# A change to a kernel

A Trainium2 kernel in raw Bass. Each change is traced through the code before it is run; then its result is given, and at the end why.

## The inputs

From the reference program:

~~~python
kernel_name = 'mk_adaln_ffn_d1_seqx_r2_4e4282'
~~~

The reference program's inputs, by name, type and shape:

~~~text
x: float32 [8, 512, 512]
cond_256: float32 [8, 128]
L0_cond_q_right: float32 [4, 128]
L0_cond_spectral_gate: float32 [1, 1, 1, 128]
L0_ffn_gate_w: float32 [8, 512]
L0_ffn_w1: float32 [8, 512, 512]
L0_ffn_w2: float32 [8, 512, 512]
~~~

## The kernel

This version passes the check below. Parts that the changes do not touch are left out, as marked.

~~~python
import numpy as np
from contextlib import ExitStack
import concourse.bass as bass
from concourse import mybir
FP32 = mybir.dt.float32
F32R = mybir.dt.float32r
FP16 = mybir.dt.float16
U32 = mybir.dt.uint32
I32 = mybir.dt.int32
ALU = mybir.AluOpType
ACT = mybir.ActivationFunctionType
AX = mybir.AxisListType
P = 128
B, T_SEQ, D = 8, 512, 512
N = B * T_SEQ
NT = N // P
E, F = 8, 512
CAP = N // E
C4 = D // P
F4 = F // P
S4 = CAP // P
LAST = E - 1
TG = 512
NG = N // TG
TPG = TG // P
CHUNKS = ((0, 8), (8, 16), (16, 24), (24, 32))
GW = 32
XRING = 4
KV, KA = 4, 3
KT = KV + KA
ROUNDS = 7
TC = P // E
NR = NT + 1
ZW = 3 * E
UNASSIGNED = 16.0
SPARE = CAP
EARLY = 7 * N // 8
NEPS = 1e-8
THRESHOLD = 0.9
KEY_ULP = 2.0 ** -23
ABOVE = 2.0 ** -24 * (1 + 2.0 ** -20)
G8, G9 = 2.0 ** -8, 2.0 ** -9
WIDTH, WIDTH1 = 0.25, 0.125
BINS = ([(0.0, 0.0 - G9)] + [(31 * k * G8, 31 * k * G8 - G9) for k in range(1, 8)]
        + [(1.25, 1.5 - G9), (447 * G8, 447 * G8 - G9), (2.25, 682 * G8), (745 * G8, 745 * G8 - G9), (3.375, 3.75 - G9),
           (4.375, 1228 * G8), (5.375, 1493 * G8), (6.375, 1755 * G8), (7.375, 2015 * G8), (8.5, 8.5 - WIDTH)])
TL = len(BINS) - 1
SPLIT = 1.25
NL = TL * E
def table(*columns):
    spans, at = {}, 0
    for name, width in columns:
        spans[name] = (at, at + width)
        at += width
    return spans, at
CF, NCF = table(("ident", P))
CG, NCG = table(("sel", E), ("slot", S4), ("start", KT), ("need", KT), ("step", ROUNDS * KT), ("offset", ROUNDS * KT),
                ("tops", NL))
CA, NCA = table(("same", P), ("ones", P), ("levels", NL))
CH, NCH = table(("iota", CAP), ("chunks", P), ("lower", P), ("diff", P), ("shift", P), ("nwrap", P), ("wrap", P),
                ("rowbase", 2))
QA, QB, QG = 13, 29, 45
QS = QG + E * C4
NQ = QS + 32
SA = [[1, -1, -1, -1], [1, 1, -1, 1], [1, 1, 1, -1], [1, -1, 1, 1]]
SB = [[1, 1, 1, 1], [-1, 1, -1, 1], [-1, 1, 1, -1], [-1, -1, 1, 1]]
def build(nc, xt_d, x_d, small_d, w1_d, w2_d, cf_d, cg_d, ca_d, ch_d, out_d):
    probs_d = nc.dram_tensor("probs_scratch", (N * ZW, 1), FP32, kind="Internal").ap()
    ctx = ExitStack()
    with ctx:
        ctx.enter_context(nc.allow_low_precision(reason="counts up to 256 are exact in float16"))
        def sb(name, shape, dt=FP32):
            return ctx.enter_context(nc.sbuf_tensor(name, shape, dt))
        def sem(name):
            return ctx.enter_context(nc.semaphore(name))
# ... lines 76 to 120 left out
        after = [sb(f"after{i}", [P, 2, CAP], FP16) for i in range(2)]
# ... lines 122 to 134 left out
        w2l = [sb(f"w2l{i}", [P, F4, D], F32R) for i in range(2)]
        xg = [sb("xg", [P, S4, D])[:, :, :], region[:, 0:S4 * D].rearrange("p (s d) -> p s d", s=S4)]
        xh = sb("xh", [P, C4, CAP], F32R)
        xl = sb("xl", [P, C4, CAP], F32R)
        hf = sb("hf", [P, 2, CAP])
        hh = sb("hh", [P, F4, CAP], F32R)
# ... lines 141 to 143 left out
        warm = sb("warm", [P, 1])
        ahead = xg[0][:, 0, :].bitcast(FP16)[:, 0:2 * TPG * 2 * E * (E - 1)].rearrange("p (b t e k) -> p b t e k", b=2, e=E, k=E - 1)
        mass = xg[0][:, 1, 0:TPG * 2 * E * (E - 1)].rearrange("p (t e k) -> p t e k", e=E, k=E - 1)
        lev = [sb("lev", [P, TPG * 2, NL], FP16)[:, :, :],
               xg[0][:, 2:4, :].rearrange("p s d -> p (s d)").bitcast(FP16)[:, 0:TPG * 2 * NL].rearrange("p (t l) -> p t l", l=NL)]
        parts = hf[:, :, 0:P]
        diag = ysb[:, :, :].rearrange("p s d -> p (s d)").rearrange("p (q c) -> p q c", c=P)
        bank = [ctx.enter_context(nc.psum_tensor(f"bank{i}", [P, 512], FP32)) for i in range(8)]
        xbank, hbank, ybank = bank[0:2], bank[2:4], bank[4:6]
        vbank = bank[6][:, 0:S4 * NR].rearrange("p (s r) -> p s r", r=NR)
        x0bank = lambda s: bank[(0, 1, 4, 5)[s]][:, :].rearrange("p (c n) -> p c n", c=C4)
        pbank, lbank, rbank, nbank = bank[1:3], [bank[0], bank[3]], bank[4:6], bank[7]
        fbank, kbank, cbank, obank, dbank = [bank[i] for i in (0, 3, 4, 5)], bank[6], bank[1:3], bank[3], bank[7]
        HALF = CAP // 2
        halved = lambda a, n: a[:, 2 * (n % 2):2 * (n % 2) + 2, HALF * (n // 2):HALF * (n // 2 + 1)]
        tiled = lambda a, e, n: halved(a, n) if e == 0 else a[:, n, :]
        paired = lambda a, e: a.rearrange("p (f n) -> p f n", f=2) if e == 0 else a
        starts_of = lambda n, e0, e1: (obank[:, 0:2 * (e1 - e0)] if n == 0 else
                                       dbank[:, 512 - 2 * (e1 - e0):512]).rearrange("p (e m) -> p e m", m=2)
        small_in, cf_in, cg_in, ca_in, ch_in = (sem(n) for n in ("small_in", "cf_in", "cg_in", "ca_in", "ch_in"))
        xt_in = [sem(f"xt_in{i}") for i in range(XRING)]
        w1_in = [sem(f"w1_in{i}") for i in range(2)]
        w2_in = sem("w2_in")
        out_base, probs_out = sem("out_base"), sem("probs_out")
        squares, roots = sem("squares"), sem("roots")
        rot_ready, diag_ready, fold_mm = sem("rot_ready"), sem("diag_ready"), sem("fold_mm")
# ... lines 170 to 179 left out
        after_ready, v_mm, gath_ready, slots_ready = (sem(n) for n in ("after_ready", "v_mm", "gath_ready", "slots_ready"))
        xg_in = [[sem(f"xg_in{b}{i}") for i in range(S4)] for b in range(2)]
        score_in = [sem(f"score_in{i}") for i in range(2)]
        xt_mm, x_hi, x_lo = sem("xt_mm"), sem("x_hi"), sem("x_lo")
        w1_term, w1_rot, w1_hi, w1_lo = sem("w1_term"), sem("w1_rot"), sem("w1_hi"), sem("w1_lo")
        w2_hi, w2_lo = sem("w2_hi"), sem("w2_lo")
# ... lines 186 to 190 left out
        def _(sp):
            sp.dma_start(small[:, :], small_d).then_inc(small_in, 16)
            def load_x(g):
                if g >= XRING:
                    sp.wait_ge(parts_mm, g - XRING + 1)
                sp.dma_start(xt[:, g % XRING], xt_d[g]).then_inc(xt_in[g % XRING], 16)
            def load_w1(e):
                if e >= 2:
                    sp.wait_ge(w1_rot, C4 * (e - 1))
                sp.dma_start(w1raw[:, e % 2], w1_d[e]).then_inc(w1_in[e % 2], 16)
            def load_w2(e):
                if e >= 1:
                    sp.wait_ge(w2_lo, e)
                if e == 1:
                    sp.wait_ge(xt_mm, S4)
                sp.dma_start(w2raw[:, :, :], w2_d[e]).then_inc(w2_in, 16)
            load_x(0)
            sp.dma_start(cf[:, :], cf_d).then_inc(cf_in, 16)
            load_x(1)
            sp.dma_start(ca[:, :], ca_d).then_inc(ca_in, 16)
            for g in range(2, NG):
                load_x(g)
            sp.dma_start(cg[:, :], cg_d).then_inc(cg_in, 16)
            sp.dma_start(ch[:, :], ch_d).then_inc(ch_in, 16)
            load_w1(0)
            load_w1(1)
            load_w2(0)
            sp.dma_start(out_d[0:EARLY, :], x_d[0:EARLY, :]).then_inc(out_base, 16)
            sp.wait_ge(prob_ready, len(CHUNKS))
            sp.dma_start(probs_d.rearrange("(p n) o -> p (n o)", p=P),
                         probs[:, :, :].rearrange("p t e -> p (t e)")).then_inc(probs_out, 16)
            sp.wait_ge(score_in[0], 16 * S4)
            sp.dma_start(out_d[EARLY:N, :], x_d[EARLY:N, :]).then_inc(out_base, 16)
            sp.dma_start(out_d[N:N + SPARE, :], x_d[0:SPARE, :]).then_inc(out_base, 16)
            for e in range(1, E):
                load_w2(e)
                if e + 1 < E:
                    load_w1(e + 1)
            for s in range(S4):
                sp.wait_ge(added[s], 16 * E)
        @block.gpsimd
        def _(pool):
            nc.gpsimd.memset(after[0][:, 0, :], 0.0).then_inc(blank_ready, 1)
            def gather_x(e):
                pool.wait_ge(gath_ready, e + 1)
                if e >= 2:
                    pool.wait_ge(xt_mm, C4 * (e - 1))
                for s in range(S4):
                    pool.indirect_dma_start(xg[e % 2][:, s, :], None, x_d,
                                            bass.IndirectOffsetOnAxis(gath[:, e, s:s + 1], 0)).then_inc(xg_in[e % 2][s], 16)
            def gather_scores(e):
                pool.wait_ge(slots_ready, e + 1)
                if e >= 2:
                    pool.wait_ge(y_ev, S4 * (e - 1))
                for s in range(S4):
                    pool.indirect_dma_start(score[:, e % 2, s:s + 1], None, probs_d,
                                            bass.IndirectOffsetOnAxis(pidx[:, e, s:s + 1], 0)).then_inc(score_in[e % 2], 16)
            def scatter(e, s):
                if 1 <= e < LAST and s == 0:
                    for k in range(S4):
                        pool.wait_ge(added[k], 16 * e)
                pool.wait_ge(y_ev, S4 * e + s + 1)
                pool.indirect_dma_start(out_d, bass.IndirectOffsetOnAxis(scat[:, e, s:s + 1], 0), ysb[:, s, :], None,
                                        compute_op=ALU.add if e < LAST else ALU.bypass).then_inc(added[s], 16)
            def gather_sums():
                pool.wait_ge(xt_mm, C4 * LAST)
                for k in range(S4):
                    pool.wait_ge(added[k], 16 * LAST)
                for s in range(S4):
                    pool.indirect_dma_start(xg[E % 2][:, s, :], None, out_d,
                                            bass.IndirectOffsetOnAxis(scat[:, LAST, s:s + 1], 0)).then_inc(xg_in[E % 2][s], 16)
            gather_x(0)
            gather_x(1)
            pool.wait_ge(probs_out, 16)
            gather_scores(0)
            for e in range(E):
                if e == LAST:
                    gather_sums()
                if e + 2 < E:
                    gather_x(e + 2)
                if e == 0:
                    pool.wait_ge(out_base, 48)
                for s in range(S4):
                    scatter(e, s)
                if e + 1 < E:
                    gather_scores(e + 1)
        @block.scalar
        def _(act):
            act.wait_ge(squares, 1)
            nc.scalar.activation(nrm[:, 4:6], nrm[:, 2:4], ACT.Sqrt).then_inc(roots, 1)
            def w1_first(e, j):
                if j == 0:
                    act.wait_ge(w1_in[e % 2], 16 * (e // 2 + 1))
                    act.wait_ge(w1_lo, C4 * e)
                nc.scalar.activation(w1rot[:, j, :], w1raw[:, e % 2, 0, :], ACT.Copy, scale=rot[:, j, 0:1]).then_inc(w1_term, 1)
            def w1_high(e, j):
                act.wait_ge(w1_rot, C4 * e + j + 1)
                if e >= 2:
                    act.wait_ge(h_mm, F4 * (e - 1))
                nc.scalar.activation(w1h[e % 2][:, j, :], w1rot[:, j, :], ACT.Copy).then_inc(w1_hi, 1)
            def w2_high(e):
                act.wait_ge(w2_in, 16 * (e + 1))
                if e >= 2:
                    act.wait_ge(y_mm, S4 * (e - 1))
                nc.scalar.activation(w2h[e % 2][:, :, :], w2raw[:, :, :], ACT.Copy).then_inc(w2_hi, 1)
            def x_high(e, j):
                act.wait_ge(xt_mm, C4 * e + j + 1)
                nc.scalar.activation(xh[:, j, :], xbank[j % 2][:, :], ACT.Copy).then_inc(x_hi, 1)
            def x_high0(s):
                act.wait_ge(xt_mm, s + 1)
                nc.scalar.activation(xh[:, :, s * P:(s + 1) * P], x0bank(s), ACT.Copy).then_inc(x_hi, 1)
            def hidden(e, f):
                n = F4 * e + f
                act.wait_ge(h_mm, n + 1)
                if n >= 2:
                    act.wait_ge(h_lo, n - 1)
                nc.scalar.activation(hf[:, n % 2, :], hbank[n % 2][:, :], ACT.Gelu).then_inc(h_act, 1)
                act.wait_ge(h_act, n + 1)
                if e >= 1:
                    act.wait_ge(y_mm, S4 * e)
                nc.scalar.activation(tiled(hh, e, f), paired(hf[:, n % 2, :], e), ACT.Copy).then_inc(h_hi, 1)
            def y_out(e, s):
                n = S4 * e + s
                act.wait_ge(y_mm, n + 1)
                if s == 0:
                    act.wait_ge(score_in[e % 2], 16 * S4 * (e // 2 + 1))
                if e >= 1:
                    act.wait_ge(added[s], 16 * e)
                nc.scalar.activation(ysb[:, s, :], ybank[n % 2][:, :], ACT.Copy,
                                     scale=score[:, e % 2, s:s + 1]).then_inc(y_ev, 1)
            nc.scalar.activation(warm[:, :], small[:, 0:1], ACT.Exp)
            def diagonal(j):
                if j == 0:
                    act.wait_ge(rot_ready, 1)
                    act.wait_ge(cf_in, 16)
                for i in range(C4):
                    last = nc.scalar.activation(diag[:, j * C4 + i, :], cfv("ident"), ACT.Copy, scale=rot[:, j, i:i + 1])
                last.then_inc(diag_ready, 1)
            def part_out(g):
                act.wait_ge(parts_mm, g + 1)
                if g >= 2:
                    act.wait_ge(logits_mm, g - 1)
                nc.scalar.activation(parts[:, g % 2, :], pbank[g % 2][:, 0:P], ACT.Copy).then_inc(parts_ev, 1)
            def exp(c):
                act.wait_ge(centred, c + 1)
                nc.scalar.activation(cent[:, c % 2], cent[:, c % 2], ACT.Exp).then_inc(exped, 1)
            def w1_folded(j):
                act.wait_ge(fold_mm, j + 1)
                nc.scalar.activation(w1rot[:, j, :], fbank[j][:, :], ACT.Copy).then_inc(w1_rot, 1)
            def rows_out(n, e0, e1):
                act.wait_ge(rows_mm, n + 1)
                w = e1 - e0
                nc.scalar.activation(rows[:, e0:e1, :, 0:NT],
                                     dbank[:, 0:2 * w * NT].rearrange("p (e m t) -> p e m t", m=2, t=NT),
                                     ACT.Copy).then_inc(rows_ready, 1)
                if n == 1:
                    nc.scalar.activation(begin[:, e0:e1], starts_of(n, e0, e1), ACT.Copy).then_inc(begin_ready, 1)
            g = 0
            for c, (_, hi) in enumerate(CHUNKS):
# ... lines 350 to 355 left out
            for r in range(ROUNDS):
                act.wait_ge(thr_ready, r + 1)
                if r >= 2:
                    act.wait_ge(cnt_mm, r - 1)
                for k in range(KV, KT):
                    last = nc.scalar.activation(hits[:, k, :], keys[:, :], ACT.Sign, bias=thr[:, r % 2, k:k + 1],
                                                accum_out=cnt[:, r % 2, k:k + 1])
                last.then_inc(cnt_a, 1)
                if r % 2 == 1:
                    w1_folded(r // 2)
                elif r >= 2:
                    w1_high(0, r // 2 - 1)
            w1_folded(3)
            w1_high(0, 3)
            rows_out(0, 0, 2)
            w2_high(0)
            nc.scalar.activation(warm[:, :], cfv("ident")[:, 0:1], ACT.Gelu)
            x_high0(0)
            x_high0(1)
            rows_out(1, 2, E)
            x_high0(2)
            w1_first(1, 0)
            for e in range(E):
                more = e + 1 < E
                hidden(e, 0)
                if e == 0:
                    x_high0(3)
                if more:
                    w1_first(e + 1, 1)
                hidden(e, 1)
                if more:
                    w1_high(e + 1, 0)
                hidden(e, 2)
                if more:
                    w1_high(e + 1, 1)
                    w1_first(e + 1, 2)
                hidden(e, 3)
                if more:
                    x_high(e + 1, 0)
                    x_high(e + 1, 1)
                    w1_first(e + 1, 3)
                    w1_high(e + 1, 2)
                    y_out(e, 0)
# ... lines 399 to 404 left out
                    if e + 2 < E:
                        w1_first(e + 2, 0)
                    y_out(e, 3)
        @block.vector
        def _(dve):
            steps = [0]
            def then(ins):
                steps[0] += 1
                ins.then_inc(dve_step, 1)
                dve.wait_ge(dve_step, steps[0])
            def rotate_w1(e, j):
                dst = w1rot[:, j, :]
                dve.wait_ge(w1_term, C4 * (e - 1) + j + 1)
                for i in range(1, C4):
                    ins = nc.vector.scalar_tensor_tensor(dst, w1raw[:, e % 2, i, :], rot[:, j, i:i + 1], dst,
                                                         ALU.mult, ALU.add)
                    if i < C4 - 1:
                        then(ins)
                ins.then_inc(w1_rot, 1)
            def w1_low(e, j0, j1):
                dve.wait_ge(w1_hi, C4 * e + j1)
                nc.vector.tensor_tensor(w1l[e % 2][:, j0:j1, :], w1rot[:, j0:j1, :], w1h[e % 2][:, j0:j1, :].bitcast(FP32),
                                        ALU.subtract).then_inc(w1_lo, j1 - j0)
            def w2_low(e):
                dve.wait_ge(w2_hi, e + 1)
                nc.vector.tensor_tensor(w2l[e % 2][:, :, :], w2raw[:, :, :], w2h[e % 2][:, :, :].bitcast(FP32),
                                        ALU.subtract).then_inc(w2_lo, 1)
            def x_low(e, j):
                dve.wait_ge(x_hi, C4 * e + j + 1)
                nc.vector.tensor_tensor(xl[:, j, :], xbank[j % 2][:, :], xh[:, j, :].bitcast(FP32),
                                        ALU.subtract).then_inc(x_lo, 1)
            def x_low0(s):
                dve.wait_ge(x_hi, s + 1)
                nc.vector.tensor_tensor(xl[:, :, s * P:(s + 1) * P], x0bank(s), xh[:, :, s * P:(s + 1) * P].bitcast(FP32),
                                        ALU.subtract).then_inc(x_lo, 1)
            def h_low(e, f):
                n = F4 * e + f
                dve.wait_ge(h_hi, n + 1)
                nc.vector.tensor_tensor(tiled(hl, e, f), paired(hf[:, n % 2, :], e), tiled(hh, e, f).bitcast(FP32),
                                        ALU.subtract).then_inc(h_lo, 1)
            def slots_after(e):
                if e < 2:
                    dve.wait_ge(off_mm, 1)
                    first = starts_of(0, 0, 2)[:, e]
                else:
                    dve.wait_ge(begin_ready, 1)
                    dve.wait_ge(v_mm, e - 1)
                    first = begin[:, e]
                for m in range(2):
                    last = nc.vector.tensor_scalar(after[e % 2][:, m, :], chv("iota"), first[:, m:m + 1], None, ALU.is_ge)
                last.then_inc(after_ready, 1)
            def slot_tables(e):
                dve.wait_ge(v_mm, e + 1)
                then(nc.vector.tensor_tensor(before_slot[:, :, :], vbank[:, :, 0:NT],
                                             cgv("slot").unsqueeze(2).to_broadcast([P, S4, NT]), ALU.is_le))
                then(nc.vector.tensor_reduce(tabg[:, :], before_slot[:, :, :], AX.X, ALU.add))
                nc.vector.tensor_tensor(gath[:, e, :], tabg[:, :], vbank[:, :, NT], ALU.add).then_inc(gath_ready, 1)
                then(nc.vector.tensor_tensor(tabf[:, :], tabg[:, :], vbank[:, :, NT], ALU.add))
                then(nc.vector.tensor_scalar(tabg[:, :], tabf[:, :], float(N - 1), None, ALU.min))
                nc.vector.tensor_scalar(pidx[:, e, :], tabg[:, :], float(ZW), float(e), ALU.mult, ALU.add)
                then(nc.vector.scalar_tensor_tensor(tabx[:, :], tabf[:, :], float(N), cgv("slot"), ALU.is_ge, ALU.mult))
                nc.vector.tensor_tensor(scat[:, e, :], tabf[:, :], tabx[:, :], ALU.add).then_inc(slots_ready, 1)
            def count_tokens(e0, e1, edges=tb):
                w = e1 - e0
                flat = lambda x: x[:, e0:e1].rearrange("p e m t -> p (e m t)")
                for m, op in enumerate((ALU.is_lt, ALU.is_equal)):
                    ins = nc.vector.tensor_tensor(mask[:, e0:e1, m, :], key[:, :, e0:e1].rearrange("p t e -> p e t"),
                                                  edges[:, e0:e1].unsqueeze(2).to_broadcast([P, w, NT]), op)
                then(ins)
                nc.vector.tensor_tensor_scan(flat(incl), seg[:, 0:w * 2 * NT], flat(mask), 0.0, ALU.mult,
                                             ALU.add).then_inc(incl_ready, 1)
# ... lines 476 to 501 left out
            def windows(c, first):
                a = probs[:, CHUNKS[c][0]:CHUNKS[c][1], first:first + E]
                return bass.AP(a.tensor, a.offset, [a.ap[0], a.ap[1], [1, E], [1, E - 1]])
            def centre(c):
                b = c % 2
                logits = lbank[b][:, 0:TPG * 2 * GW].rearrange("p (t x) -> p t x", x=GW)[:, :, 0:E]
                dve.wait_ge(logits_mm, 2 * (c + 1))
                then(nc.vector.tensor_reduce(rmax[:, b], logits, AX.X, ALU.max))
                nc.vector.tensor_tensor(cent[:, b], logits, rmax[:, b].unsqueeze(2).to_broadcast([P, TPG * 2, E]),
                                        ALU.subtract).then_inc(centred, 1)
            def assign(c):
                b, w, sl = c % 2, TPG * 2, slice(*CHUNKS[c])
# ... lines 514 to 544 left out
            def close_keys(c):
                sl = slice(*CHUNKS[c])
                nc.vector.tensor_tensor(key[:, sl], key[:, sl], left[:, :, :], ALU.max).then_inc(key_ready, 1)
                dve.wait_ge(key_ready, c + 1)
# ... lines 549 to 567 left out
            for r in range(ROUNDS):
# ... lines 569 to 571 left out
                for k in range(KV):
                    last = nc.vector.tensor_scalar(hits[:, k, :], keys[:, :], thr[:, now, k:k + 1], None, ALU.is_ge, ALU.add,
                                                   accum_out=cnt[:, now, k:k + 1])
                last.then_inc(cnt_v, 1)
                if r == 0:
                    nc.vector.tensor_scalar(scale[:, 1:2], scale[:, 0:1], 3.0, -0.5, ALU.add, ALU.mult)
# ... lines 578 to 581 left out
                if r + 1 < ROUNDS:
                    nc.vector.tensor_tensor(nxt[:, :], base[:, now, :], table("offset", r + 1), ALU.add)
                else:
                    nc.vector.tensor_scalar(edge[:, 0:1], base[:, now, 0:1], scale[:, 1:2], top[:, 0:1], ALU.mult, ALU.add)
                dve.wait_ge(cnt_mm, r + 1)
                then(nc.vector.scalar_tensor_tensor(passed[:, :], cbank[now][:, 0:KT], 0.0, cgv("need"), ALU.add,
                                                    ALU.is_ge, accum_out=best[:, :]))
                if r + 1 < ROUNDS:
                    nc.vector.scalar_tensor_tensor(thr[:, new, :], table("step", r), best[:, :], nxt[:, :], ALU.mult,
                                                   ALU.add).then_inc(thr_ready, 1)
                    dve.wait_ge(thr_ready, r + 2)
                else:
                    nc.vector.scalar_tensor_tensor(edge[:, 1:2], scale[:, 2:3], best[:, :], edge[:, 0:1],
                                                   ALU.mult, ALU.add).then_inc(base_ready, 1)
            w1_low(0, 0, 1)
            dve.wait_ge(tb_mm, 1)
            dve.wait_ge(ch_in, 16)
            count_tokens(0, 2, kbank)
            nc.vector.tensor_copy(tb[:, :], kbank[:, 0:E])
            nc.vector.tensor_copy(rows[:, :, :, NT], chv("rowbase").unsqueeze(1).to_broadcast([P, E, 2])).then_inc(rows_ready, 1)
            slots_after(0)
            w1_low(0, 1, 2)
            slot_tables(0)
            slots_after(1)
            w1_low(0, 2, 3)
            slot_tables(1)
            w1_low(0, 3, C4)
            count_tokens(2, E)
            x_low0(0)
            x_low0(1)
            x_low0(2)
            slots_after(2)
            w2_low(0)
            for e in range(E):
                more, later = e + 1 < E, e + 2 < E
                if e >= 1:
                    w2_low(e)
                if e >= 1 and more:
                    rotate_w1(e + 1, 0)
                if e >= 1 and later:
                    slots_after(e + 2)
                h_low(e, 0)
                if e == 0:
                    x_low0(3)
                    slot_tables(2)
                    rotate_w1(1, 0)
                elif more:
                    rotate_w1(e + 1, 1)
                h_low(e, 1)
                if e == 0:
                    rotate_w1(1, 1)
                elif later:
                    slot_tables(e + 2)
                h_low(e, 2)
                if more:
                    rotate_w1(e + 1, 2)
                h_low(e, 3)
                if more:
                    x_low(e + 1, 0)
                    x_low(e + 1, 1)
                if more:
                    rotate_w1(e + 1, 3)
# ... lines 644 to 647 left out
            def y_sum(s):
                n = S4 * LAST + s
                dve.wait_ge(y_mm, n + 1)
                if s == 0:
                    dve.wait_ge(score_in[LAST % 2], 16 * S4 * (LAST // 2 + 1))
                dve.wait_ge(added[s], 16 * LAST)
                dve.wait_ge(xg_in[E % 2][s], 16 * (E // 2 + 1))
                nc.vector.scalar_tensor_tensor(ysb[:, s, :], ybank[n % 2][:, :], score[:, LAST % 2, s:s + 1], xg[E % 2][:, s, :],
                                               ALU.mult, ALU.add).then_inc(y_ev, 1)
            for s in range(S4):
                y_sum(s)
        @block.tensor
        def _(pe):
            ident = cfv("ident")
            def slot_rows(e):
                pe.wait_ge(after_ready, e + 1)
                pe.wait_ge(rows_ready, 2 if e < 2 else 3)
                if e >= 1:
                    pe.wait_ge(slots_ready, e)
                for s in range(S4):
                    for m in range(2):
                        last = nc.tensor.matmul(vbank[:, s, :], after[e % 2][:, m, s * P:(s + 1) * P], rows[:, e, m, :],
                                                start=(m == 0), stop=(m == 1))
                last.then_inc(v_mm, 1)
            def transpose_x(e, chunks):
                for s in range(S4):
                    pe.wait_ge(xg_in[e % 2][s], 16 * (e // 2 + 1))
                for j in chunks:
                    if e >= 1 and C4 * e + j >= C4 + 2:
                        pe.wait_ge(x_lo, C4 * e + j - 1)
                    elif e == 1:
                        pe.wait_ge(x_lo, C4)
                    for s in range(S4):
                        last = nc.tensor.transpose(xbank[j % 2][:, s * P:(s + 1) * P], xg[e % 2][:, s, j * P:(j + 1) * P], ident)
                    last.then_inc(xt_mm, 1)
            def transpose_x0(s):
                pe.wait_ge(xg_in[0][s], 16)
                for j in range(C4):
                    last = nc.tensor.transpose(x0bank(s)[:, j, :], xg[0][:, s, j * P:(j + 1) * P], ident)
                last.then_inc(xt_mm, 1)
            def keep_clock(n, spare, blank=None):
                at, row = (cav("ones"), chv("iota")) if blank is None else (blank[:, 0:P], blank)
                for _ in range(n):
                    nc.tensor.matmul(spare[:, :], at, row, start=True, stop=True)
            def split_product(dst, ah, al, bh, bl, first, last):
                nc.tensor.matmul(dst, ah, bh, start=first, stop=False)
                nc.tensor.matmul(dst, ah, bl, start=False, stop=False)
                return nc.tensor.matmul(dst, al, bh, start=False, stop=last)
            def layer1(e, f):
                if f == 0:
                    pe.wait_ge(w1_lo, C4 * (e + 1))
                n = F4 * e + f
                if n >= 2:
                    pe.wait_ge(h_act, n - 1)
                fs = slice(f * P, (f + 1) * P)
                dst = hbank[n % 2][:, :]
                for j in range(C4):
                    if f == 0:
                        pe.wait_ge(x_hi, C4 * e + j + 1)
                    nc.tensor.matmul(dst, w1h[e % 2][:, j, fs], xh[:, j, :], start=(j == 0), stop=False)
                    nc.tensor.matmul(dst, w1l[e % 2][:, j, fs], xh[:, j, :], start=False, stop=False)
                for j in range(C4):
                    if f == 0:
                        pe.wait_ge(x_lo, C4 * e + j + 1)
                    last = nc.tensor.matmul(dst, w1h[e % 2][:, j, fs], xl[:, j, :], start=False, stop=(j == C4 - 1))
                last.then_inc(h_mm, 1)
            def layer1_half(n):
                if n == 0:
                    pe.wait_ge(w1_lo, C4)
                if n % 2 == 0:
                    pe.wait_ge(x_hi, S4 // 2 * (1 + n // 2))
                if n >= 2:
                    pe.wait_ge(h_act, n - 1)
                ns = slice(HALF * (n // 2), HALF * (n // 2 + 1))
                for i in range(2):
                    f = 2 * (n % 2) + i
                    fs = slice(f * P, (f + 1) * P)
                    dst = hbank[n % 2][:, i * HALF:(i + 1) * HALF]
                    for j in range(C4):
                        nc.tensor.matmul(dst, w1h[0][:, j, fs], xh[:, j, ns], start=(j == 0), stop=False)
                        nc.tensor.matmul(dst, w1l[0][:, j, fs], xh[:, j, ns], start=False, stop=False)
                    if n % 2 == 0 and i == 0:
                        pe.wait_ge(x_lo, S4 // 2 * (1 + n // 2))
                    for j in range(C4):
                        last = nc.tensor.matmul(dst, w1h[0][:, j, fs], xl[:, j, ns], start=False, stop=(j == C4 - 1))
                last.then_inc(h_mm, 1)
            def layer2(e, s):
                if s == 0:
                    pe.wait_ge(w2_lo, e + 1)
                n = S4 * e + s
                if n >= 2:
                    pe.wait_ge(y_ev, n - 1)
                ss = slice(s * P, (s + 1) * P)
                for f in range(F4):
                    if e == 0:
                        if f == 0:
                            pe.wait_ge(h_lo, 2 if s < 2 else F4)
                    elif s == 0:
                        pe.wait_ge(h_lo, F4 * e + f + 1)
                    last = split_product(ybank[n % 2][:, :], hh[:, f, ss], hl[:, f, ss],
                                         w2h[e % 2][:, f, :], w2l[e % 2][:, f, :], f == 0, f == F4 - 1)
                last.then_inc(y_mm, 1)
            def gate(g):
                pe.wait_ge(xt_in[g % XRING], 16 * (g // XRING + 1))
                if g >= 2:
                    pe.wait_ge(parts_ev, g - 1)
                for j in range(C4):
                    for u in range(TPG):
                        last = nc.tensor.matmul(pbank[g % 2][u * GW:(u + 1) * GW, 0:P], gfold[:, j, :],
                                                xt[:, g % XRING, j, u * P:(u + 1) * P], start=(j == 0), stop=(j == C4 - 1))
                last.then_inc(parts_mm, 1)
            def logits_by_token(g):
                c = g // 2
                if c >= 2 and g % 2 == 0:
                    pe.wait_ge(centred, c - 1)
                pe.wait_ge(parts_ev, g + 1)
                at = g % 2 * P
                nc.tensor.transpose(lbank[c % 2][:, at:at + P], parts[:, g % 2, :], ident).then_inc(logits_mm, 1)
            def count_ahead(c):
                pe.wait_ge(ahead_ready, c + 1)
                for k in range(E - 1):
                    last = nc.tensor.matmul(rbank[c % 2][:, 0:TPG * 2 * E], cav("same"), ahead[:, c % 2, :, :, k],
                                            start=(k == 0), stop=(k == E - 2))
                last.then_inc(rank_mm, 1)
            def count_levels(c):
                pe.wait_ge(lev_ready, c + 1)
                for t in range(TPG * 2):
                    last = nc.tensor.matmul(nbank[:, 0:NL], cav("ones"), lev[c % 2][:, t, :],
                                            start=(c == 0 and t == 0), stop=(c == len(CHUNKS) - 1 and t == TPG * 2 - 1))
                last.then_inc(lev_mm, 1)
            def fold(j, i):
                term = nc.tensor.matmul(fbank[j][:, :], diag[:, j * C4 + i, :], w1raw[:, 0, i, :],
                                        start=(i == 0), stop=(i == C4 - 1))
                if i == C4 - 1:
                    term.then_inc(fold_mm, 1)
            def folds(q0, q1):
                for q in range(q0, q1):
                    fold(q // C4, q % C4)
# ... lines 786 to 815 left out
            def turn_keys(h):
                pe.wait_ge(key_ready, 2 * (h + 1))
                return nc.tensor.transpose(kbank[:, h * P:(h + 1) * P],
                                           key[:, h * TC:(h + 1) * TC, :].rearrange("p t e -> p (t e)"), ident)
# ... lines 820 to 832 left out
            keep_clock(5, nbank)
            def count_before(n, e0, e1):
                pe.wait_ge(incl_ready, n + 1)
                w = e1 - e0
                starts_out = starts_of(n, e0, e1)
                ends = incl[:, e0:e1, :, NT - 1]
                nc.tensor.matmul(starts_out, chv("lower"), ends, start=True, stop=False)
                nc.tensor.matmul(starts_out[:, :, 1], cav("ones"), ends[:, :, 0], start=False, stop=True).then_inc(off_mm, 1)
                steps_out = dbank[:, 0:2 * w * NT].rearrange("p (e m t) -> p e m t", m=2, t=NT)
                ends = incl[:, e0:e1, :, NT - 1:NT].to_broadcast([P, w, 2, NT])
                nc.tensor.matmul(steps_out, chv("diff"), incl[:, e0:e1], start=True, stop=False)
                nc.tensor.matmul(steps_out, chv("shift"), ends, start=False, stop=False)
                nc.tensor.matmul(steps_out[:, :, 1, :], chv("nwrap"), incl[:, e0:e1, 0, :], start=False, stop=False)
                nc.tensor.matmul(steps_out[:, :, 1, :], chv("wrap"), ends[:, :, 0, :],
                                 start=False, stop=True).then_inc(rows_mm, 1)
            pe.wait_ge(w1_rot, C4)
            count_before(0, 0, 2)
            keep_clock(2, cbank[1])
            slot_rows(0)
            keep_clock(9, cbank[1])
            slot_rows(1)
            keep_clock(8, cbank[1])
            transpose_x0(0)
            keep_clock(3, cbank[1])
            transpose_x0(1)
            count_before(1, 2, E)
            transpose_x0(2)
            for e in range(E):
                if e == 0:
                    layer1_half(0)
                    transpose_x0(3)
                    slot_rows(2)
                    layer1_half(1)
                    layer1_half(2)
                    layer1_half(3)
                else:
                    layer1(e, 0)
                    layer1(e, 1)
                    if e + 2 < E:
                        slot_rows(e + 2)
                    layer1(e, 2)
                    layer1(e, 3)
# ... lines 875 to 879 left out
                if e + 1 < E:
                    transpose_x(e + 1, (2, 3))
                for s in range(2 if e == 0 else 1, S4):
                    layer2(e, s)
def shape_constants():
# ... lines 885 to 919 left out
def kernel(x, cond_256, L0_cond_q_right, L0_cond_spectral_gate, L0_ffn_gate_w, L0_ffn_w1, L0_ffn_w2):
# ... lines 921 to 936 left out
    for name, a in (("xt", xt), ("x", rows), ("small", small), ("w1", w1), ("w2", w2), ("cf", cf), ("cg", cg), ("ca", ca), ("ch", ch)):
        arrays[f"in_{name}"] = a
        aps.append(nc.dram_tensor(f"in_{name}", a.shape, mybir.dt.from_np(a.dtype), kind="ExternalInput").ap())
    out = nc.dram_tensor("out", (N + SPARE, D), FP32, kind="ExternalOutput").ap()
# ... lines 941 to 944 left out
~~~

## The check

Each version is built for the chip and then run in the instruction-level simulator with its race detector on. The run must end, and the outputs must be finite and agree with the reference within bounds. A version can fail by a data race, a semaphore race, a deadlock, NaN or inf, wrong values, a read of memory that it has not written, or a refusal by the build. The simulator fills memory that was never written with NaN and refuses most reads of bytes that still belong to an earlier tile.

## Change 1, to the kernel above

~~~diff
--- before.py
+++ after.py
@@ -34,7 +34,6 @@
 ZW = 3 * E
 UNASSIGNED = 16.0
 SPARE = CAP
-EARLY = 7 * N // 8
 NEPS = 1e-8
 THRESHOLD = 0.9
 KEY_ULP = 2.0 ** -23
@@ -46,6 +45,9 @@
            (4.375, 1228 * G8), (5.375, 1493 * G8), (6.375, 1755 * G8), (7.375, 2015 * G8), (8.5, 8.5 - WIDTH)])
 TL = len(BINS) - 1
 SPLIT = 1.25
+X0_PARTS = ((slice(0, C4),), (slice(0, 2), slice(2, C4)), (slice(0, C4),), (slice(0, C4),))
+X0_DONE = ((1,), (2, 3), (4,), (5,))
+X0 = X0_DONE[-1][-1]
 NL = TL * E
 def table(*columns):
     spans, at = {}, 0
@@ -202,7 +204,7 @@
                 if e >= 1:
                     sp.wait_ge(w2_lo, e)
                 if e == 1:
-                    sp.wait_ge(xt_mm, S4)
+                    sp.wait_ge(xt_mm, X0)
                 sp.dma_start(w2raw[:, :, :], w2_d[e]).then_inc(w2_in, 16)
             load_x(0)
             sp.dma_start(cf[:, :], cf_d).then_inc(cf_in, 16)
@@ -213,15 +215,15 @@
             sp.dma_start(cg[:, :], cg_d).then_inc(cg_in, 16)
             sp.dma_start(ch[:, :], ch_d).then_inc(ch_in, 16)
             load_w1(0)
-            load_w1(1)
             load_w2(0)
-            sp.dma_start(out_d[0:EARLY, :], x_d[0:EARLY, :]).then_inc(out_base, 16)
+            sp.dma_start(out_d[0:N, :], x_d[0:N, :]).then_inc(out_base, 16)
+            sp.dma_start(out_d[N:N + SPARE, :], x_d[0:SPARE, :]).then_inc(out_base, 16)
             sp.wait_ge(prob_ready, len(CHUNKS))
             sp.dma_start(probs_d.rearrange("(p n) o -> p (n o)", p=P),
                          probs[:, :, :].rearrange("p t e -> p (t e)")).then_inc(probs_out, 16)
-            sp.wait_ge(score_in[0], 16 * S4)
-            sp.dma_start(out_d[EARLY:N, :], x_d[EARLY:N, :]).then_inc(out_base, 16)
-            sp.dma_start(out_d[N:N + SPARE, :], x_d[0:SPARE, :]).then_inc(out_base, 16)
+            for s in range(S4):
+                sp.wait_ge(xg_in[0][s], 16)
+            load_w1(1)
             for e in range(1, E):
                 load_w2(e)
                 if e + 1 < E:
@@ -234,7 +236,7 @@
             def gather_x(e):
                 pool.wait_ge(gath_ready, e + 1)
                 if e >= 2:
-                    pool.wait_ge(xt_mm, C4 * (e - 1))
+                    pool.wait_ge(xt_mm, X0 + C4 * (e - 2))
                 for s in range(S4):
                     pool.indirect_dma_start(xg[e % 2][:, s, :], None, x_d,
                                             bass.IndirectOffsetOnAxis(gath[:, e, s:s + 1], 0)).then_inc(xg_in[e % 2][s], 16)
@@ -253,7 +255,7 @@
                 pool.indirect_dma_start(out_d, bass.IndirectOffsetOnAxis(scat[:, e, s:s + 1], 0), ysb[:, s, :], None,
                                         compute_op=ALU.add if e < LAST else ALU.bypass).then_inc(added[s], 16)
             def gather_sums():
-                pool.wait_ge(xt_mm, C4 * LAST)
+                pool.wait_ge(xt_mm, X0 + C4 * (LAST - 1))
                 for k in range(S4):
                     pool.wait_ge(added[k], 16 * LAST)
                 for s in range(S4):
@@ -269,7 +271,7 @@
                 if e + 2 < E:
                     gather_x(e + 2)
                 if e == 0:
-                    pool.wait_ge(out_base, 48)
+                    pool.wait_ge(out_base, 32)
                 for s in range(S4):
                     scatter(e, s)
                 if e + 1 < E:
@@ -294,11 +296,12 @@
                     act.wait_ge(y_mm, S4 * (e - 1))
                 nc.scalar.activation(w2h[e % 2][:, :, :], w2raw[:, :, :], ACT.Copy).then_inc(w2_hi, 1)
             def x_high(e, j):
-                act.wait_ge(xt_mm, C4 * e + j + 1)
+                act.wait_ge(xt_mm, X0 + C4 * (e - 1) + j + 1)
                 nc.scalar.activation(xh[:, j, :], xbank[j % 2][:, :], ACT.Copy).then_inc(x_hi, 1)
             def x_high0(s):
-                act.wait_ge(xt_mm, s + 1)
-                nc.scalar.activation(xh[:, :, s * P:(s + 1) * P], x0bank(s), ACT.Copy).then_inc(x_hi, 1)
+                for done, js in zip(X0_DONE[s], X0_PARTS[s]):
+                    act.wait_ge(xt_mm, done)
+                    nc.scalar.activation(xh[:, js, s * P:(s + 1) * P], x0bank(s)[:, js], ACT.Copy).then_inc(x_hi, 1)
             def hidden(e, f):
                 n = F4 * e + f
                 act.wait_ge(h_mm, n + 1)
@@ -430,11 +433,11 @@
                 nc.vector.tensor_tensor(w2l[e % 2][:, :, :], w2raw[:, :, :], w2h[e % 2][:, :, :].bitcast(FP32),
                                         ALU.subtract).then_inc(w2_lo, 1)
             def x_low(e, j):
-                dve.wait_ge(x_hi, C4 * e + j + 1)
+                dve.wait_ge(x_hi, X0 + C4 * (e - 1) + j + 1)
                 nc.vector.tensor_tensor(xl[:, j, :], xbank[j % 2][:, :], xh[:, j, :].bitcast(FP32),
                                         ALU.subtract).then_inc(x_lo, 1)
             def x_low0(s):
-                dve.wait_ge(x_hi, s + 1)
+                dve.wait_ge(x_hi, X0_DONE[s][-1])
                 nc.vector.tensor_tensor(xl[:, :, s * P:(s + 1) * P], x0bank(s), xh[:, :, s * P:(s + 1) * P].bitcast(FP32),
                                         ALU.subtract).then_inc(x_lo, 1)
             def h_low(e, f):
@@ -682,9 +685,10 @@
                     last.then_inc(xt_mm, 1)
             def transpose_x0(s):
                 pe.wait_ge(xg_in[0][s], 16)
-                for j in range(C4):
-                    last = nc.tensor.transpose(x0bank(s)[:, j, :], xg[0][:, s, j * P:(j + 1) * P], ident)
-                last.then_inc(xt_mm, 1)
+                for js in X0_PARTS[s]:
+                    for j in range(C4)[js]:
+                        last = nc.tensor.transpose(x0bank(s)[:, j, :], xg[0][:, s, j * P:(j + 1) * P], ident)
+                    last.then_inc(xt_mm, 1)
             def keep_clock(n, spare, blank=None):
                 at, row = (cav("ones"), chv("iota")) if blank is None else (blank[:, 0:P], blank)
                 for _ in range(n):
@@ -703,7 +707,7 @@
                 dst = hbank[n % 2][:, :]
                 for j in range(C4):
                     if f == 0:
-                        pe.wait_ge(x_hi, C4 * e + j + 1)
+                        pe.wait_ge(x_hi, X0 + C4 * (e - 1) + j + 1)
                     nc.tensor.matmul(dst, w1h[e % 2][:, j, fs], xh[:, j, :], start=(j == 0), stop=False)
                     nc.tensor.matmul(dst, w1l[e % 2][:, j, fs], xh[:, j, :], start=False, stop=False)
                 for j in range(C4):
@@ -714,8 +718,10 @@
             def layer1_half(n):
                 if n == 0:
                     pe.wait_ge(w1_lo, C4)
-                if n % 2 == 0:
-                    pe.wait_ge(x_hi, S4 // 2 * (1 + n // 2))
+                if n == 0:
+                    pe.wait_ge(x_hi, X0_DONE[1][0])
+                if n == 2:
+                    pe.wait_ge(x_hi, X0)
                 if n >= 2:
                     pe.wait_ge(h_act, n - 1)
                 ns = slice(HALF * (n // 2), HALF * (n // 2 + 1))
@@ -724,6 +730,8 @@
                     fs = slice(f * P, (f + 1) * P)
                     dst = hbank[n % 2][:, i * HALF:(i + 1) * HALF]
                     for j in range(C4):
+                        if n == 0 and i == 0 and j == 2:
+                            pe.wait_ge(x_hi, X0_DONE[1][1])
                         nc.tensor.matmul(dst, w1h[0][:, j, fs], xh[:, j, ns], start=(j == 0), stop=False)
                         nc.tensor.matmul(dst, w1l[0][:, j, fs], xh[:, j, ns], start=False, stop=False)
                     if n % 2 == 0 and i == 0:
~~~

### Trace

1. The diff, hunk by hunk.
- Constants: `EARLY` goes. `X0_PARTS`, `X0_DONE = ((1,), (2, 3), (4,), (5,))` and `X0 = 5` are added.
- `load_w2`: for e = 1 the `xt_mm` wait changes from 4 to 5.
- SP order: `out_d[0:N]` and the spare rows are copied in two DMAs before the probs store. The `score_in[0]` wait goes. `load_w1(1)` moves behind waits on `xg_in[0][s]`.
- `gather_x`, `gather_sums`: the `xt_mm` waits become `X0 + C4*(e-2)` and `X0 + C4*(LAST-1)`.
- Pool: the `out_base` wait changes from 48 to 32.
- `x_high`: shifted `xt_mm` wait. `x_high0`: one copy per part, from `x0bank(s)[:, js]` into `xh`.
- `x_low`, `x_low0`: shifted `x_hi` waits.
- `transpose_x0`: one `xt_mm` increment per part.
- `layer1`, `layer1_half`: shifted `x_hi` waits, and a new wait at n = 0, i = 0, j = 2.

2. Semaphore counts for expert 0.
`transpose_x0(0)` takes `xt_mm` to 1. `transpose_x0(1)` takes it to 2 after j = 0, 1 and to 3 after j = 2, 3. Slots 2 and 3 give 4 and 5.
`x_hi` follows the same sequence: 1, then 2 and 3, then 4, then 5.
`x_lo` still gets one increment per `x_low0`, so it ends at 4 after expert 0. The unchanged `x_lo` waits in `transpose_x`, `layer1` and `layer1_half` keep their meaning.

3. Later experts: is every shifted wait off by exactly the one extra increment?
Transpose (e, j) brings `xt_mm` to 5 + 4(e−1) + j + 1.
- `x_high(1,0)` waits 6, `x_high(4,2)` waits 20, `x_high(7,3)` waits 33. Each equals the count after that transpose.
- `x_low` and `layer1` use the same formula on `x_hi`, and it matches.
- `gather_x(2)` waits 5, which is all transposes out of `xg[0]`. `gather_x(7)` waits 25, the end of expert 5, the earlier user of `xg[1]`.
- `gather_sums` waits 29, the end of expert 6, the last reader of `xg[0]`.
- `load_w2(1)` waits 5, the end of expert 0's transposes as before.
Lines 875 to 879 and 399 to 404 are left out and are not guessed at. The printed counts agree.

4. `layer1_half`: does a matmul read `xh` before it is copied?
For n = 0, `ns` is 0:256, which is slots 0 and 1.
`x_hi >= 2` covers slot 0 whole and slot 1 for j = 0, 1. Before j = 2 the line `pe.wait_ge(x_hi, X0_DONE[1][1])` waits for 3, which covers j = 2, 3.
n = 1 follows on PE behind those waits. n = 2 reads slots 2 and 3 and waits `x_hi >= 5`.
The `xl` reads wait `x_lo >= 2` and `>= 4`. `x_low0(1)` waits `x_hi >= 3`, so both ScalarE copies of `bank[1]` are complete before VectorE reads it. The SBUF side is ordered.

5. SP reordering: a cycle, or a lost wait?
`load_w1(1)` now waits for `xg_in[0][s] >= 16`. `gather_x(0)` needs `gath_ready >= 1`, from `slot_tables(0)`. That needs `v_mm`, `after_ready` and `rows_ready`, and none of the printed lines on that path waits for `w1_in[1]`.
The first wait on `w1_in[1]` is `w1_first(1, 0)`, placed after `x_high0(2)`. PE's `layer1_half(0)` needs `w1_lo >= 4` from expert 0 only. No cycle forms.
When SP waits on `xg_in[0][s]` the target is 16. The next increment comes from `gather_x(2)`, in a multiple of 16 and after the first gather has been consumed, so 16 means the first gather has landed.
`w1raw[:, 1]` has no printed reader before that load.
`out_base`: two DMAs of 16 each, total 32, and Pool waits for the full 32 before the first `scatter`. The two destinations, rows 0:4096 and 4096:4608, are disjoint. The removed `score_in[0]` wait only delayed DMAs that read `x_d` and write `out_d`, whose next accessor is behind the `out_base` wait.

6. The split of slot 1 in PSUM: what does PE do while ScalarE makes the first copy?
`x0bank(1)` is `bank[(0, 1, 4, 5)[1]]`, that is `bank[1]`, shape [128, 512] fp32. This is 2 KiB per partition, one bank, viewed as [128, 4, 128].
PE stream for s = 1:
- wait `xg_in[0][1] >= 16`;
- transpose j = 0 into columns 0:128;
- transpose j = 1 into columns 128:256, `xt_mm` becomes 2;
- transpose j = 2 into columns 256:384;
- transpose j = 3 into columns 384:512, `xt_mm` becomes 3.
Between j = 1 and j = 2 the loop `for js in X0_PARTS[s]` has no wait.
ScalarE stream for s = 1: `act.wait_ge(xt_mm, done)` with done = 2, then a copy from `x0bank(1)[:, 0:2]`, columns 0:256 of `bank[1]` on all 128 partitions, then a wait for 3.
Is the first copy ordered against transposes j = 2 and 3? It does not wait for them, since its value 2 is reached before they complete. They do not wait for it either: the first PE wait on `x_hi >= 2` is in `layer1_half(0)`, after `count_before(1, 2, E)` and `transpose_x0(2)`. No semaphore links the two in either direction.

7. Do disjoint columns make that safe?
The bytes differ: 0:256 are read while 256:512 are written. The Trainium skill, page "PSUM — Partial Sum Buffer", states that two engines on one bank and quadrant at once collide whether they touch the same bytes or disjoint columns. It also states that PSUM has to be guarded by bank and quadrant, not by address.
Both accesses span partitions 0 to 127, so all four quadrants of `bank[1]` are shared. A ScalarE read and a TensorE write of one bank are therefore unordered: a PSUM bank conflict.
Before the change, ScalarE read `bank[1]` only at `xt_mm >= 2`, after all four transposes. Slots 0, 2 and 3 keep a single part and keep that order.

8. Operand legality.
`range(C4)[js]` yields 0, 1 or 2, 3. `xh[:, js, 128:256]` and `x0bank(1)[:, js]` are both [128, 2, 128]. ScalarE reads PSUM and writes SBUF as before, and every column it reads was written by a transpose behind the wait. No memory is added.

9. Weighing.
The counts of steps 2 to 4 match, and step 5 finds neither a cycle nor an ambiguous wait. The one fault is in steps 6 and 7: the first `x_high0(1)` copy reads `bank[1]` with no order against transposes j = 2, 3 into the same bank. The missing order is structural and holds on every schedule, although an overlap in time depends on when ScalarE arrives. The remaining doubt is whether the race detector judges PSUM by bank or only by byte, and a byte-only detector would let this version through. The forecast is a data race in the form of a PSUM bank conflict on `bank[1]` during expert 0.

Verdict before the run: it fails with a data race (chance of passing: 17 in 100).

### Result

The version failed with a data race.

~~~text
PsumBankConflict: PSUM bank conflict (core 0): Activation READ(bank1) and the earlier PE WRITE(bank1) both use PSUM bank 1, partitions 0-31, and nothing orders them: the earlier instruction is PE instruction #314 and engine Activation is only synchronized with PE instructions through #312.
Prior Instruction I-2241 :  PE Matmult out=[dt.float32@bank1_set+384:[[512, 128], [1, 128]]] in=[dt.float32@cf_set:[[128, 128], [1, 128]], dt.float32@xg_set+896:[[2048, 128], [1, 128]]] start_tensor_calc=True stop_tensor_calc=True is_transpose=True tile_size=(128, 128) tile_position=(0, 0)  update:S[xt_mm]++1
Current Instruction I-615 : ACT Activation wait:S[xt_mm]>=2 out=[dt.float32r@xh_set+128:[[2048, 128], [512, 2], [1, 128]]] in=[dt.float32@bank1_set:[[512, 128], [1, 256]], 0, 1, 0] func=ActivationFunctionType.Copy  update:S[x_hi]++1
~~~

## Trying a fix

Steps 6 and 7 found this. I-615 is the first `x_high0(1)` copy, released at `xt_mm>=2`. I-2241 is slot 1's last transpose, j = 3, PE #314, into bank 1 from column 384. PE needs `x_hi >= 2` before slot 1's second part.

~~~diff
--- before.py
+++ after.py
@@ -686,5 +686,7 @@
             def transpose_x0(s):
                 pe.wait_ge(xg_in[0][s], 16)
-                for js in X0_PARTS[s]:
+                for done, js in zip(X0_DONE[s], X0_PARTS[s]):
+                    if js.start > 0:
+                        pe.wait_ge(x_hi, done - 1)
                     for j in range(C4)[js]:
                         last = nc.tensor.transpose(x0bank(s)[:, j, :], xg[0][:, s, j * P:(j + 1) * P], ident)
~~~

For slot 1, `done - 1` is 2, so transposes j = 2 and 3 follow the first copy and the second copy follows them at `xt_mm >= 3`. No count changes. The new risk is a cycle, but ScalarE reaches the first copy through waits fed only by earlier PE work, VectorE and DMAs. A second fault behind the first, around the moved loads, remains possible though none is visible. Chance of passing: 90 in 100.

The patched version passed the check.

The run confirms that the wait on `x_hi` removes the bank conflict and brings no cycle; the patched version was not run on a chip. The try's list of what feeds ScalarE's waits was incomplete: `w1_high(0, j)` waits on `w1_rot`, which ScalarE's own earlier `w1_folded` raises. The list also rested partly on left-out lines, 350 to 355 among them. The patch cures the fault: slot 1's j = 2, 3 transposes follow the first copy out of `bank[1]`. It gives up their overlap with that copy and keeps the split. Slots 0, 2 and 3 gain no wait, since `js.start` is 0 there.

## Why change 1 failed

The deciding rule comes from the Trainium skill, "PSUM — Partial Sum Buffer": two engines must be ordered per bank and quadrant, even on disjoint columns. Before the change, slot 1's single increment of `xt_mm` followed all four transposes, so the value 2 protected the copy.

A chip would be harmed whenever the two accesses overlap in time: the page reports `PSUM_COLLISION`, status 1004, and wrong read data (not run).

The trace in hindsight. Steps 6 and 7 decided it, with the right bank and the right wait. The result settles step 9's doubt: the detector judges PSUM by bank.

Two statements are false. Step 5, "only delayed DMAs that read `x_d` and write `out_d`": `load_w2(1)` and every later SP load also stood behind that wait. Step 7, "ScalarE read `bank[1]` only at `xt_mm >= 2`": `part_out` reads it earlier as `pbank[0]`, behind `parts_mm`. Neither affects the finding.

The counts 6, 20, 33, 25, 29 and 32 hold. Steps 3 and 5 rested partly on left-out lines. The trace named no second fault, and the patched version showed none.

To carry over. When a group of PE writes to PSUM is split so that a reader can start on the first part, check whether the later parts land in the same bank and quadrant. Disjoint columns do not separate the two engines; another bank, another quadrant or a semaphore between them does.
